# A change to a kernel

A Trainium2 kernel in raw Bass. Each change is traced through the code before it is run; then its result is given, and at the end why.

## The inputs

From the reference program:

~~~python
kernel_name = 'mk_flamingo_gated_d1_seqx_r4_00dab9'
~~~

The reference program's inputs, by name, type and shape:

~~~text
x: float32 [4, 512, 512]
ctx_512: float32 [4, 512, 128]
g_xattn: float32 [1]
g_ffn: float32 [1]
L0_xattn_Wq: float32 [512, 512]
L0_xattn_Wkv_expand: float32 [1024, 128]
L0_xattn_Wout: float32 [512, 512]
L0_ffn_w_gating: float32 [2, 512, 2048]
L0_ffn_w_linear: float32 [2048, 512]
~~~

## The kernel

This version passes the check below. Parts that the changes do not touch are left out, as marked.

~~~python
from contextlib import ExitStack
from itertools import count
import concourse.bass as bass
from concourse import mybir
F32 = mybir.dt.float32
F32R = mybir.dt.float32r
F16 = mybir.dt.float16
BF16 = mybir.dt.bfloat16
FP8 = mybir.dt.float8e4
U16 = mybir.dt.uint16
ALU = mybir.AluOpType
ACT = mybir.ActivationFunctionType
AX = mybir.AxisListType
P = 128
HEADS_IN_GROUP = 4
HD = P // HEADS_IN_GROUP
PARTS = 3 * HD
STACK = PARTS + 2
W_SCALE = -(2.0**-20)
A_SCALE = 2.0**-8
EPS = 1e-5
# ... lines 22 to 30 stand in the diff
    L = ctxT.shape[1]
    F = w_linear.shape[0]
    TT = S // P
    KD = D // P
    GROUPS = D // P
    FT = F // P
    SCALE = float(HD) ** -0.5
    assert L == P and S == 512 and D == 512 and TT == 4 and GROUPS == 4
    MAX_UNITS = [(q, h, 2) for q in (0, 1) for h in (0, 2)] + [(q, h, 1) for q in (2, 3) for h in range(4)]
    NM = len(MAX_UNITS)
    FULL_RATE = 256
    def number(n, g):
        return GROUPS * n + g
    def stack_turn(n, g):
        return 2 * n + g // 2 + 1
# ... lines 46 to 63 stand in the diff
        return c % 3 == 2
    with ExitStack() as stack:
        def sb(name, shape, dt):
            return stack.enter_context(nc.sbuf_tensor(name, shape, dt))
        def sem(name):
            return stack.enter_context(nc.semaphore(name))
# ... lines 70 to 73 left out
        w_down = sb("w_down", [P, FT, D], BF16)
# ... lines 75 to 78 left out
        x_tile = [sb(f"x_tile{i}", [P, D], F32) for i in range(2)]
        hT_hi, hT_lo = (sb(f"hT_{s}", [P, KD, S], F32R) for s in ("hi", "lo"))
        ctx_raw = sb("ctx_raw", [P, S], F32)
        ctx_hi, ctx_lo = (sb(f"ctx_{s}", [P, S], F32R) for s in ("hi", "lo"))
        k_part = [sb(f"k_part_{s}", [P, S], F32R) for s in ("hi", "lo")]
        q_stack = [sb(f"q_stack{i}", [P, HEADS_IN_GROUP, S], F32R) for i in range(2)]
        k_stack = [sb(f"k_stack{i}", [P, HEADS_IN_GROUP, S], F32R) for i in range(2)]
# ... lines 86 to 89 left out
        row_max = sb("row_max", [P, TT * HEADS_IN_GROUP], F32)
        neg_hi, neg_lo = (sb(f"neg_{s}", [TT * HEADS_IN_GROUP, P], F32R) for s in ("hi", "lo"))
        att = sb("att", [P, S], F32)
        attT_hi, attT_lo = (sb(f"attT_{s}", [P, GROUPS, S], F32R) for s in ("hi", "lo"))
        h2T = att[:, :].bitcast(FP8).rearrange("p (k t) -> p k t", k=KD)
        aT = big[:, :].bitcast(F16).rearrange("p (j t) -> p j t", j=FT)
        q_part = [sb(f"q_part_{s}", [P, S], F32R) for s in ("hi", "lo")]
        gelu, y_bf = ([half[:, 256 * i:256 * i + 256].bitcast(BF16) for i in range(2)] for half in q_part)
        w_raw = [x_res[:, i, :] for i in range(TT)]
        w_raw += [w_down[:, 8 + 2 * i:10 + 2 * i, :].rearrange("p j f -> p (j f)").bitcast(F32) for i in range(4)]
# ... lines 100 to 105 stand in the diff
        ones = sb("ones", [P, HD], F32)
        gate_raw = sb("gate_raw", [P, 2], F32)
        gate = sb("gate", [P, 2], F32)
# ... lines 109 to 113 left out
        psum = [stack.enter_context(nc.psum_tensor(f"scoresT{i}", [P, 2, 512], F32)) for i in range(2)]
        work = [stack.enter_context(nc.psum_tensor(f"work{i}", [P, 512], F32)) for i in range(2)]
# ... lines 116 to 118 left out
        consts_ready = sem("consts_ready")
        const_step = sem("const_step")
        ones_ready = sem("ones_ready")
        gates_in = sem("gates_in")
        gates_ready = sem("gates_ready")
# ... lines 124 to 130 stand in the diff
        conv_step_dve = sem("conv_step_dve")
        conv_step_pool = sem("conv_step_pool")
        conv_dve = sem("conv_dve")
        conv_pool = sem("conv_pool")
        x_in = [sem(f"x_in{i}") for i in range(2)]
        x_res_in = sem("x_res_in")
        ctx_in = sem("ctx_in")
        ctx_hi_ready, ctx_lo_ready = sem("ctx_hi_ready"), sem("ctx_lo_ready")
        ln1_moments, ln1_rstd, h1_ready = sem("ln1_moments"), sem("ln1_rstd"), sem("h1_ready")
        h1T_ps, hT_hi_ready, hT_lo_ready = sem("h1T_ps"), sem("hT_hi_ready"), sem("hT_lo_ready")
        k_ps, k_hi_ready, k_lo_ready = sem("k_ps"), sem("k_hi_ready"), sem("k_lo_ready")
        q_ps, q_hi_ready, q_lo_ready = sem("q_ps"), sem("q_hi_ready"), sem("q_lo_ready")
        k_stacked = [sem(f"k_stacked{i}") for i in range(2)]
        q_stacked = [sem(f"q_stacked{i}") for i in range(2)]
        rows_stacked = [sem(f"rows_stacked{i}") for i in range(2)]
        v_ps, v_ready = sem("v_ps"), sem("v_ready")
        max_ps, max_ready, maxT_ps, neg_ready = sem("max_ps"), sem("max_ready"), sem("maxT_ps"), sem("neg_ready")
        scores_ps, exp_ready, tri_ready = sem("scores_ps"), sem("exp_ready"), sem("tri_ready")
        pv_done, inverse_ready, att_ready = sem("pv_done"), sem("inverse_ready"), sem("att_ready")
        attT_hi_ready, attT_lo_ready = sem("attT_hi_ready"), sem("attT_lo_ready")
        proj_ps, x2_ready = sem("proj_ps"), sem("x2_ready")
        ln2_moments, ln2_rstd, h2_ready = sem("ln2_moments"), sem("ln2_rstd"), sem("h2_ready")
        h2T_ps, h2T_ready = sem("h2T_ps"), sem("h2T_ready")
        gate_ps, ff1_ps, gelu_ready, act_ready = sem("gate_ps"), sem("ff1_ps"), sem("gelu_ready"), sem("act_ready")
        y_ps, y_ready, out_ready, out_stored = sem("y_ps"), sem("y_ready"), sem("out_ready"), sem("out_stored")
        block = stack.enter_context(nc.Block())
        held_values = count()
        def wait_apart(queue, semaphore, value):
            if not isinstance(value, int):
                with queue.register(f"{semaphore.name}_{next(held_values)}") as held:
                    queue.reg_mov(held, value)
                    queue.wait_ge(consts_ready, 3)
                    queue.wait_ge(semaphore, held)
                return
            queue.wait_ge(consts_ready, 3)
            queue.wait_ge(semaphore, value)
        def round_chunk(engine, queue, c, step, done):
            kind, a, k, m = chunks[c]
            dst = w_up[:, k, a, 512 * m:512 * m + 512] if kind == "gating" else w_down[:, a, :]
            before = converted_by_dve(c) if is_dve_chunk(c) else c + 1 - converted_by_dve(c)
            raw = w_raw[ring_place(c)]
# ... lines 172 to 183 stand in the diff
                   else w_linear[P * a:P * a + P, :])
            engine.dma_start(w_raw[ring_place(c)], src).then_inc(chunk_in[ring_place(c)], 16)
        @block.sync
        def _(sp):
            def load_x_tile(n, tt):
                sp.dma_start(x_tile[tt % 2][:, :],
                             x[bass.ds(n, 1), P * tt:P * tt + P, :].rearrange("a p d -> (a p) d")
                             ).then_inc(x_in[tt % 2], 16)
            def load_ctx(n):
                sp.dma_start(ctx_raw[:, :], ctxT[bass.ds(n, 1), :, :].rearrange("a p s -> (a p) s")
                             ).then_inc(ctx_in, 16)
            def load_x_res(n):
                sp.dma_start(x_res[:, :, :], x[bass.ds(n, 1), :, :].rearrange("a (t p) d -> (a p) t d", p=P)
                             ).then_inc(x_res_in, 16)
            def to_stack(dst, part, src, done):
                sp.dma_start(dst[HD * part:HD * part + HD, :, :].bitcast(F32), src[:, :].bitcast(F32)
                             ).then_inc(done, 16)
            def stack_keys(n, g):
                dst, done = k_stack[g % 2], k_stacked[g % 2]
                sp.wait_ge(k_hi_ready, number(n, g) + 1)
                to_stack(dst, 0, k_part[0], done)
                to_stack(dst, 1, k_part[0], done)
                sp.wait_ge(k_lo_ready, number(n, g) + 1)
                to_stack(dst, 2, k_part[1], done)
            def stack_queries(n, g):
                dst, done = q_stack[g % 2], q_stacked[g % 2]
                sp.wait_ge(q_hi_ready, number(n, g) + 1)
                to_stack(dst, 0, q_part[0], done)
                to_stack(dst, 2, q_part[0], done)
                sp.wait_ge(q_lo_ready, number(n, g) + 1)
                to_stack(dst, 1, q_part[1], done)
            def stack_rows(n, g):
                for i, part in enumerate((neg_hi, neg_lo)):
                    sp.wait_ge(neg_ready, 2 * number(n, g) + 1 + i)
                    sp.dma_start(q_stack[g % 2][PARTS + i:PARTS + i + 1, :, :].bitcast(F32), part[:, :].bitcast(F32)
# ... lines 219 to 222 left out
            sp.dma_start(wkv_raw, wkvT[:, :]).then_inc(wkv_in, 16)
            sp.dma_start(wq_raw.rearrange("p (k o) -> p k o", k=KD), wqT.rearrange("(k p) o -> p k o", p=P)
                         ).then_inc(wq_in, 16)
            for i, g_in in enumerate((g_xattn, g_ffn)):
                sp.dma_start(gate_raw[:, i:i + 1], g_in.rearrange("(o a) -> o a", o=1).broadcast_to([P, 1])
                             ).then_inc(gates_in, 16)
            for tt in (2, 3):
                sp.wait_ge(h1T_ps, tt - 1)
                load_x_tile(0, tt)
            for c in range(RING - 2):
                if c == RING // 2:
                    sp.wait_ge(w_lo_ready, 1)
                load_chunk(sp, c)
            sp.dma_start(wo_raw.rearrange("p (k o) -> p k o", k=KD), woT.rearrange("(k p) o -> p k o", p=P)
# ... lines 237 to 242 left out
            def batch(n, last):
                first = isinstance(n, int) and n == 0
                if not first:
                    wait_apart(sp, out_stored, 64 * n)
                    load_x_res(n)
                if not last:
                    sp.wait_ge(h2T_ps, TT * n)
                    load_x_tile(n + 1, 0)
                    load_x_tile(n + 1, 1)
                    sp.wait_ge(ctx_lo_ready, n + 1)
                    load_ctx(n + 1)
                for g in range(GROUPS):
                    if g == 1 and not last:
                        for tt in (2, 3):
                            sp.wait_ge(h1T_ps, TT * (n + 1) + tt - 1)
                            load_x_tile(n + 1, tt)
                    if g < 2 or not last:
                        wait_apart(sp, scores_ps, 8 * number(n, g + 1))
                        stack_keys(n, g + 2)
                        stack_queries(n, g + 2)
# ... lines 263 to 271 stand in the diff
                                 x_res[:, tt, :]).then_inc(out_stored, 16)
            batch(0, False)
            with sp.Fori(1, B - 1) as n:
                batch(n, False)
            batch(B - 1, True)
            sp.wait_ge(out_stored, 64 * B)
        @block.tensor
        def _(pe):
            def three_products(dst, pairs, first=True, final=True):
                terms = [(a, b) for s_hi, s_lo, m_hi, m_lo in pairs for a, b in
                         ((s_hi, m_hi), (s_hi, m_lo), (s_lo, m_hi))]
                for i, (a, b) in enumerate(terms):
                    last = nc.tensor.matmul(dst, a, b, start=(first and i == 0),
                                            stop=(final and i == len(terms) - 1))
                return last
            def transpose_h1(n, tt):
                pe.wait_ge(h1_ready, TT * n + tt + 1)
                for k in range(KD):
                    last = nc.tensor.transpose(work[tt % 2][:, P * k:P * k + P], x_tile[tt % 2][:, P * k:P * k + P],
                                               ident[:, :])
                last.then_inc(h1T_ps, 1)
            def project_keys(n, g):
                if g % GROUPS == 0:
                    pe.wait_ge(ctx_hi_ready, n + g // GROUPS + 1)
                    pe.wait_ge(ctx_lo_ready, n + g // GROUPS + 1)
                f = slice(P * (g % GROUPS), P * (g % GROUPS) + P)
                three_products(work[0][:, :], [(wkv_hi[:, f], wkv_lo[:, f], ctx_hi[:, :], ctx_lo[:, :])]
                               ).then_inc(k_ps, 1)
            def project_queries(n, g):
                if g % GROUPS == 0:
                    pe.wait_ge(hT_hi_ready, TT * (n + g // GROUPS + 1))
                    pe.wait_ge(hT_lo_ready, TT * (n + g // GROUPS + 1))
                f = slice(P * (g % GROUPS), P * (g % GROUPS) + P)
                three_products(work[1][:, :], [(wq_hi[:, k, f], wq_lo[:, k, f], hT_hi[:, k, :], hT_lo[:, k, :])
                                               for k in range(KD)]).then_inc(q_ps, 1)
            def project_values(n, tt):
                t = slice(P * tt, P * tt + P)
                three_products(work[tt % 2][:, :],
                               [(ctx_hi[:, t], ctx_lo[:, t], wkv_hi[:, D:2 * D], wkv_lo[:, D:2 * D])]
                               ).then_inc(v_ps, 1)
            def max_unit(n, g, u):
                if u == 0:
                    pe.wait_ge(k_stacked[g % 2], 48 * stack_turn(n, g))
                    pe.wait_ge(q_stacked[g % 2], 48 * stack_turn(n, g))
                if u >= 2:
                    pe.wait_ge(max_ready, NM * number(n, g) + u - 1)
# ... lines 318 to 320 left out
                for i in range(count):
                    dst = work[u % 2][:, width * i:width * i + width]
                    nc.tensor.matmul(dst, q_stack[g % 2][0:PARTS, h0 + i, P * tt:P * tt + P],
                                     k_stack[g % 2][0:PARTS, h0 + i, 0:width], start=True, stop=False)
                    last = nc.tensor.matmul(dst[:, keys - P:keys], ident_bf[:, :], mask_bf[:, :],
                                            start=False, stop=True)
# ... lines 327 to 333 stand in the diff
                if kt == 0 and pair == 0:
                    pe.wait_ge(rows_stacked[g % 2], 32 * stack_turn(n, g))
                if kt == 0 and g == 0:
                    pe.wait_ge(act_ready, 2 * FT * n)
                else:
                    pe.wait_ge(exp_ready, unit - 1)
                for i in range(2):
                    h = 2 * pair + i
                    width = max(S - P * kt, FULL_RATE)
                    last = nc.tensor.matmul(psum[pair][:, i, S - width:S],
# ... lines 344 to 346 left out
            def values_unit(n, g, kt):
                pe.wait_ge(tri_ready, TT * number(n, g) + kt + 1)
                if kt == 0 and g == 0:
                    pe.wait_ge(v_ready, TT * (n + 1))
                    pe.wait_ge(h2T_ready, TT * n)
                elif kt == 0:
                    pe.wait_ge(att_ready, number(n, g))
                for dst, is_sum in ((ps_att, False), (ps_sum, True)):
                    for h in range(HEADS_IN_GROUP):
                        r = slice(HD * h, HD * h + HD)
                        c = HD * (HEADS_IN_GROUP * g + h)
                        last = nc.tensor.matmul(dst[r, P * kt:S], ones[:, :] if is_sum else values[:, kt, c:c + HD],
# ... lines 359 to 361 left out
            def project_out(n, tt, groups):
# ... lines 363 to 365 left out
                last = three_products(work[tt % 2][:, :],
                                      [(attT_hi[:, g, t], attT_lo[:, g, t], wo_hi[:, g, :], wo_lo[:, g, :])
                                       for g in groups], groups[0] == 0, groups[-1] == GROUPS - 1)
                if groups[-1] == GROUPS - 1:
                    last.then_inc(proj_ps, 1)
            def transpose_h2(n, tt):
# ... lines 372 to 374 left out
                else:
                    pe.wait_ge(h2T_ready, TT * n + tt - 1)
                for k in range(KD):
                    last = nc.tensor.transpose(ps_h2T[tt % 2][:, P * k:P * k + P],
                                               x_tile[tt % 2][:, P * k:P * k + P], ident[:, :])
                last.then_inc(h2T_ps, 1)
            def up(n, j):
                if j == 0:
                    pe.wait_ge(h2T_ready, TT * (n + 1))
                for i, ready in ((0, gate_ps), (1, ff1_ps)):
                    if j < 2:
                        wait_apart(pe, exp_ready, 8 * number(n, 4))
                    else:
                        wait_apart(pe, act_ready, 2 * (FT * n + j - 2) + 1)
                    for k in range(KD):
                        last = nc.tensor.matmul(psum[i][:, j % 2, :], w_up[:, k, i, P * j:P * j + P], h2T[:, k, :],
                                                start=(k == 0), stop=(k == KD - 1))
                    last.then_inc(ready, 1)
            def down(n, tt):
# ... lines 394 to 399 stand in the diff
            def slot(n, g, order):
                for what in order:
                    kind, arg = what[0], what[1:]
                    if kind == "S":
                        scores_unit(n, g, int(arg[0]), int(arg[1]))
                    elif kind == "V":
                        values_unit(n, g, int(arg))
                    elif kind == "M":
                        u = int(arg)
                        if u == 0 and g == 1 and "H0" in order:
                            pe.wait_ge(hT_lo_ready, TT * (n + 1) + 1)
                        elif u == 1 and g == 1 and "H0" in order:
                            pe.wait_ge(hT_lo_ready, TT * (n + 1) + 2)
                        elif u == 0 and "K" in order:
# ... lines 414 to 421 stand in the diff
                    elif kind == "H":
                        tt = int(arg)
                        if tt == 0:
# ... lines 425 to 452 stand in the diff
            for tt in range(TT):
                if tt >= 2:
                    pe.wait_ge(hT_lo_ready, tt - 1)
# ... lines 456 to 464 left out
            for tt in range(TT):
                if tt == 0:
                    pe.wait_ge(k_lo_ready, 1)
                elif tt == 1:
                    pe.wait_ge(q_lo_ready, 1)
# ... lines 470 to 472 left out
            for u in range(NM):
                if u < 2:
                    pe.wait_ge(v_ready, 3 + u)
# ... lines 476 to 482 stand in the diff
            def batch(n, last):
                slot(n, 0, SLOT)
                slot(n, 1, SLOT if last else SLOT_1)
                slot(n, 2, [s for s in SLOT if s not in ("K", "Q")] if last else SLOT_2)
                slot(n, 3, [s for s in SLOT_3 if s[0] in "SV"] if last else SLOT_3)
# ... lines 488 to 495 stand in the diff
                for tt in (2, 3):
                    pe.wait_ge(x2_ready, TT * n + tt - 1)
                    project_out(n, tt, range(GROUPS))
                    transpose_h2(n, tt - 2)
                if not last:
# ... lines 501 to 511 stand in the diff
                    if tt >= 2:
                        pe.wait_ge(y_ready, TT * n + tt - 1)
                    elif not last:
# ... lines 515 to 521 left out
        def _(act):
            def copy(dst, src, done):
                nc.scalar.activation(dst, src, ACT.Copy).then_inc(done, 1)
            def split_ctx(n):
                act.wait_ge(ctx_in, 16 * (n + 1))
                copy(ctx_hi[:, :], ctx_raw[:, :], ctx_hi_ready)
            def hT_tile(n, tt):
                act.wait_ge(h1T_ps, TT * n + tt + 1)
                copy(hT_hi[:, :, P * tt:P * tt + P], work[tt % 2][:, :].rearrange("p (k t) -> p k t", k=KD),
                     hT_hi_ready)
            def keys_hi(n, g):
                act.wait_ge(k_ps, number(n, g) + 1)
                if g >= 1:
                    act.wait_ge(k_stacked[(g - 1) % 2], 48 * stack_turn(n, g - 1))
                copy(k_part[0][:, :], work[0][:, :], k_hi_ready)
            def queries_hi(n, g):
                act.wait_ge(q_ps, number(n, g) + 1)
                if g >= 1:
                    act.wait_ge(q_stacked[(g - 1) % 2], 48 * stack_turn(n, g - 1))
                if g == 2:
                    act.wait_ge(out_ready, TT * n)
                copy(q_part[0][:, :], work[1][:, :], q_hi_ready)
            def values_tile(n, tt):
                act.wait_ge(v_ps, TT * n + tt + 1)
                copy(values[:, tt, :], work[tt % 2][:, :], v_ready)
            def exp_unit(n, g, kt, pair):
# ... lines 548 to 551 left out
                nc.scalar.activation(probs[kt % 2][:, 2 * pair:2 * pair + 2, 0:q], psum[pair][:, :, P * kt:S],
                                     ACT.Exp, scale=SCALE).then_inc(exp_ready, 1)
# ... lines 554 to 556 left out
            def h2T_tile(n, tt):
                wait_apart(act, h2T_ps, TT * n + tt + 1)
                nc.scalar.activation(h2T[:, :, P * tt:P * tt + P], ps_h2T[tt % 2][:, :].rearrange("p (k t) -> p k t", k=KD),
                                     ACT.Copy, saturate=False).then_inc(h2T_ready, 1)
            def scale_chunk(group, u):
                if (group, u) not in chunk_after_unit:
                    return
                c = chunk_after_unit[group, u]
# ... lines 565 to 582 stand in the diff
                    hT_tile(n + 1, 3)
                first = isinstance(n, int) and n == 0
                if first:
                    scale_chunk(g + 1, -2)
                if g < 2 or not last:
                    keys_hi(n, g + 2)
                if first:
                    scale_chunk(g + 1, -1)
                if g < 2 or (g == 3 and not last):
                    queries_hi(n, g + 2)
                for kt in range(TT):
                    for pair in range(2):
                        exp_unit(n, g, kt, pair)
                        if first and kt >= 1:
                            for u in UNITS_AFTER[kt, pair]:
                                scale_chunk(g + 1, u)
# ... lines 599 to 617 left out
            scale_chunk(0, -2)
            keys_hi(0, 0)
            scale_chunk(0, -1)
# ... lines 621 to 623 left out
            for u in range(NM):
                scale_chunk(0, u)
# ... lines 626 to 629 left out
            def batch(n, last):
                for g in range(GROUPS):
# ... lines 632 to 636 left out
                attT_part(n, GROUPS - 1)
# ... lines 638 to 644 left out
                for j in range(FT):
                    if j == 0 and not last:
                        wait_apart(act, q_stacked[1], 48 * stack_turn(n, 5))
                    act.wait_ge(gate_ps, FT * n + j + 1)
                    if j >= 2:
# ... lines 650 to 655 stand in the diff
                    if tt >= 2:
                        act.wait_ge(out_ready, TT * n + tt - 1)
                    nc.scalar.activation(y_bf[tt % 2], work[tt % 2][:, :], ACT.Copy,
                                         scale=1.0 / (W_SCALE * A_SCALE)).then_inc(y_ready, 1)
# ... lines 660 to 664 left out
        def _(dve):
            def subtract(dst, a, b, done):
                nc.vector.tensor_tensor(dst, a, b, ALU.subtract).then_inc(done, 1)
            def statistics(src, i, made, before):
                nc.vector.bn_stats(stats[:, i, :], src).then_inc(made, 1)
                wait_apart(dve, made, 2 * before + 1)
                nc.vector.bn_aggr(moments[:, i, :], stats[:, i, :]).then_inc(made, 1)
            def normal(src, dst, i, rstd_made, done, before):
                dve.wait_ge(rstd_made, 2 * before + 2)
                nc.vector.tensor_scalar(dst, src, moments[:, i, 0:1], rstd[:, i:i + 1], ALU.subtract, ALU.mult
                                        ).then_inc(done, 1)
            def statistics_1(n, tt):
                dve.wait_ge(x_in[tt % 2], 16 * (2 * n + tt // 2 + 1))
                statistics(x_tile[tt % 2][:, :], tt % 2, ln1_moments, TT * n + tt)
            def normal_1(n, tt):
                normal(x_tile[tt % 2][:, :], x_tile[tt % 2][:, :], tt % 2, ln1_rstd, h1_ready, TT * n + tt)
            def hT_low(n, tt):
                dve.wait_ge(hT_hi_ready, TT * n + tt + 1)
                t = slice(P * tt, P * tt + P)
                subtract(hT_lo[:, :, t], work[tt % 2][:, :].rearrange("p (k t) -> p k t", k=KD),
                         hT_hi[:, :, t].bitcast(F32), hT_lo_ready)
            def keys_low(n, g):
                dve.wait_ge(k_hi_ready, number(n, g) + 1)
                subtract(k_part[1][:, :], work[0][:, :], k_part[0][:, :].bitcast(F32), k_lo_ready)
            def queries_low(n, g):
                dve.wait_ge(q_hi_ready, number(n, g) + 1)
                subtract(q_part[1][:, :], work[1][:, :], q_part[0][:, :].bitcast(F32), q_lo_ready)
            def max_unit(n, g, u):
# ... lines 693 to 695 left out
                if u == 0 and not (isinstance(n, int) and n == 0 and g == 0):
                    dve.wait_ge(maxT_ps, number(n, g))
                dve.wait_ge(max_ps, NM * number(n, g) + u + 1)
                nc.vector.reduce_max(row_max[:, :].rearrange("p (h t) -> p h t", t=TT)[:, h0:h0 + count, tt],
# ... lines 700 to 706 stand in the diff
                nc.vector.tensor_scalar(neg_hi[:, :], src, -1.0, None, ALU.mult).then_inc(neg_ready, 1)
                dve.wait_ge(neg_ready, 2 * number(n, g) + 1)
                nc.vector.scalar_tensor_tensor(out=neg_lo[:, :], in0=src, scalar=-1.0, in1=neg_hi[:, :].bitcast(F32),
                                               op0=ALU.mult, op1=ALU.subtract).then_inc(neg_ready, 1)
# ... lines 711 to 716 left out
            def add_attention(n, tt):
# ... lines 718 to 720 left out
                nc.vector.scalar_tensor_tensor(out=x_res[:, tt, :], in0=work[tt % 2][:, :], scalar=gate[:, 0:1],
                                               in1=x_res[:, tt, :], op0=ALU.mult, op1=ALU.add).then_inc(x2_ready, 1)
# ... lines 723 to 725 left out
            def normal_2(n, tt):
                if tt >= 2:
                    dve.wait_ge(h2T_ps, TT * n + tt - 1)
                normal(x_res[:, tt, :], x_tile[tt % 2][:, :], tt % 2, ln2_rstd, h2_ready, TT * n + tt)
            def activations(n, j):
                dve.wait_ge(ff1_ps, FT * n + j + 1)
                dve.wait_ge(gelu_ready, FT * n + j + 1)
                nc.vector.scalar_tensor_tensor(out=aT[:, j, :], in0=psum[1][:, j % 2, :], scalar=A_SCALE / W_SCALE,
                                               in1=gelu[j % 2], op0=ALU.mult, op1=ALU.mult).then_inc(act_ready, 1)
                dve.wait_ge(act_ready, 2 * (FT * n + j) + 1)
                bits = aT[:, j, :].bitcast(U16)
                nc.vector.tensor_scalar(bits, bits, BITS_MAGIC, BITS_MAGIC, ALU.add, ALU.subtract
                                        ).then_inc(act_ready, 1)
            def prepare_chunk(group, u):
# ... lines 740 to 746 stand in the diff
                if before >= 0 and is_dve_chunk(before):
# ... lines 748 to 753 stand in the diff
                nc.vector.tensor_scalar(magic, magic, LEAST_MAGIC, None, ALU.max).then_inc(magic_ready, 1)
                if c >= 1 and is_dve_chunk(c - 1):
                    round_chunk(nc.vector, dve, c - 1, conv_step_dve, conv_dve)
                if c == NC - 1 and is_dve_chunk(c):
                    round_chunk(nc.vector, dve, c, conv_step_dve, conv_dve)
            for i in range(2):
                nc.vector.memset(k_stack[i][PARTS:PARTS + 2, :, :].bitcast(F32), 1.0).then_inc(ones_ready, 1)
            for tt in (0, 1):
                statistics_1(0, tt)
            for tt in (0, 1):
                normal_1(0, tt)
            dve.wait_ge(w_hi_ready, 1)
            subtract(wkv_lo[:, :], wkv_raw, wkv_hi[:, :].bitcast(F32), w_lo_ready)
            hT_low(0, 0)
            hT_low(0, 1)
# ... lines 769 to 773 left out
            subtract(wq_lo[:, :, :].rearrange("p k o -> p (k o)"), wq_raw,
                     wq_hi[:, :, :].rearrange("p k o -> p (k o)").bitcast(F32), w_lo_ready)
            hT_low(0, 2)
            hT_low(0, 3)
            prepare_chunk(0, -2)
            keys_low(0, 0)
            prepare_chunk(0, -1)
            queries_low(0, 0)
            for u in range(NM):
                max_unit(0, 0, u)
                prepare_chunk(0, u)
            negated_max(0, 0)
            dve.wait_ge(w_hi_ready, 3)
            subtract(wo_lo[:, :, :].rearrange("p k o -> p (k o)"), wo_raw,
                     wo_hi[:, :, :].rearrange("p k o -> p (k o)").bitcast(F32), w_lo_ready)
            keys_low(0, 1)
# ... lines 790 to 798 stand in the diff
                if g < 2 or not last:
                    keys_low(n, g + 2)
                if first:
                    prepare_chunk(g + 1, -1)
                if g < 2 or not last:
                    queries_low(n, g + 2)
                if g == 1 and not last:
                    hT_low(n + 1, 0)
                    hT_low(n + 1, 1)
                for u in range(NM):
                    if g < 3 or not last:
                        max_unit(n, g + 1, u)
                    if first:
                        prepare_chunk(g + 1, u)
                    for i, u_stats, u_normal in ((0, 2, 5), (1, 6, 9)):
                        if u == u_stats and prepare:
                            statistics_1(n + 1, 2 * g + i)
                        elif u == u_normal and prepare:
# ... lines 817 to 822 stand in the diff
                    slot(n, g, last)
                for first in (0, 2):
                    for tt in (first, first + 1):
                        add_attention(n, tt)
                        statistics_2(n, tt)
                    for tt in (first, first + 1):
# ... lines 829 to 834 stand in the diff
                                                   in1=x_res[:, tt, :], op0=ALU.mult, op1=ALU.add
                                                   ).then_inc(out_ready, 1)
            dve.wait_ge(gates_ready, 1)
# ... lines 838 to 842 left out
        def _(pool):
            def ctx_low(n):
                pool.wait_ge(ctx_hi_ready, n + 1)
                nc.gpsimd.tensor_tensor(ctx_lo[:, :], ctx_raw[:, :], ctx_hi[:, :].bitcast(F32), ALU.subtract
                                        ).then_inc(ctx_lo_ready, 1)
            def inverse_deviation(moments_made, rstd_made, n, tt):
                one = rstd[:, tt % 2:tt % 2 + 1]
                wait_apart(pool, moments_made, 2 * (TT * n + tt) + 2)
                nc.gpsimd.tensor_scalar(one, moments[:, tt % 2, 1:2], EPS, None, ALU.add).then_inc(rstd_made, 1)
                pool.wait_ge(rstd_made, 2 * (TT * n + tt) + 1)
                nc.gpsimd.tensor_tensor(one, one, minus_half[:, :], ALU.pow).then_inc(rstd_made, 1)
            def attT_low(n, g):
                pool.wait_ge(attT_hi_ready, number(n, g) + 1)
                nc.gpsimd.tensor_tensor(attT_lo[:, g, :], att[:, :], attT_hi[:, g, :].bitcast(F32), ALU.subtract
                                        ).then_inc(attT_lo_ready, 1)
            nc.gpsimd.memset(ident[:, :], 0.0).then_inc(const_step, 1)
# ... lines 859 to 862 left out
            nc.gpsimd.affine_select(out=ident[:, :], in_=ident[:, :], compare_op=ALU.not_equal, fill=1.0, base=0,
# ... lines 864 to 867 left out
            nc.gpsimd.tensor_copy(ident_bf[:, :], ident[:, :]).then_inc(consts_ready, 1)
# ... lines 869 to 873 left out
            def convert_chunks(group, units):
                for u in units:
                    if (group, u) in chunk_after_unit and not is_dve_chunk(chunk_after_unit[group, u]):
                        round_chunk(nc.gpsimd, pool, chunk_after_unit[group, u], conv_step_pool, conv_pool)
            convert_chunks(0, range(-2, NM))
            def batch(n, last):
                first = isinstance(n, int) and n == 0
                for g in range(GROUPS):
                    if first:
                        convert_chunks(g + 1, (-2, -1))
                    for kt in range(TT):
                        wait_apart(pool, exp_ready, 8 * number(n, g) + 2 * kt + 2)
                        tile = probs[kt % 2][:, :, 0:P]
                        nc.gpsimd.affine_select(out=tile, in_=tile, compare_op=ALU.is_ge, fill=0.0, base=0,
                                                pattern=[[0, HEADS_IN_GROUP], [1, P]], channel_multiplier=-1
# ... lines 889 to 891 left out
                        if first:
                            convert_chunks(g + 1, ((0, 1), (2, 3, 4), (5, 6, 7), range(8, NM))[kt])
                        if g == 1 and kt == 1 and not last:
                            ctx_low(n + 1)
                        if g < 2 and kt in (1, 2) and not last:
                            inverse_deviation(ln1_moments, ln1_rstd, n + 1, 2 * g + kt - 1)
# ... lines 898 to 903 stand in the diff
            batch(B - 1, True)
def kernel(x, ctx_512, g_xattn, g_ffn, L0_xattn_Wq, L0_xattn_Wkv_expand, L0_xattn_Wout, L0_ffn_w_gating,
           L0_ffn_w_linear):
# ... lines 907 to 910 left out
    def interleave(w):
        rows, cols = w.shape
        w = w.reshape(rows, cols // P, HEADS_IN_GROUP, HD)
        return w.transpose(0, 1, 3, 2).reshape(rows, cols)
    wkvT = _np.asarray(L0_xattn_Wkv_expand).T
    host = {
# ... lines 917 to 920 left out
        "wqT": interleave(_np.asarray(L0_xattn_Wq).T),
        "wkvT": _np.concatenate([interleave(wkvT[:, :wkvT.shape[1] // 2]), wkvT[:, wkvT.shape[1] // 2:]], axis=1),
        "woT": _np.asarray(L0_xattn_Wout).T,
# ... lines 924 to 937 left out
~~~

## The check

Each version is built for the chip and then run in the instruction-level simulator with its race detector on. The run must end, and the outputs must be finite and agree with the reference within bounds. A version can fail by a data race, a semaphore race, a deadlock, NaN or inf, wrong values, a read of memory that it has not written, or a refusal by the build. The simulator fills memory that was never written with NaN and refuses most reads of bytes that still belong to an earlier tile. The race detector takes semaphore waits and drains, with what follows from them, as order. Queue order serves between TensorE's matmuls and transposes, except in the row-tile case below; on another engine it does not order a compute instruction's write after an earlier compute instruction's read, whatever the distance. It also counts as data races, when nothing orders them, two engines on one PSUM bank and 32-partition quadrant, reads included; two matmuls from different row tiles of one tiling mode into one bank and quadrant; and two Pool instructions in which different Q7 cores both read or both write the same 16 partitions, the cores being counted from each operand's start partition. A wait on an engine's compute instruction covers its earlier compute instructions. Most reads of SBUF or PSUM bytes last written under another tensor's name are refused, padding included.

## Change 1, to the kernel above

~~~diff
--- before.py
+++ after.py
@@ -22,9 +22,9 @@
 MASKED = -1.0e30
 LEAST_MAGIC = 1.5 * 2.0**-6
 BITS_MAGIC = 1.5 * 2.0**30
-SLOT = "K Q S00 S01 S10 M0 S11 M1 V0 M2 S20 M3 S21 M4 V1 M5 S30 M6 S31 M7 V2 M8 M9 M10 M11 T V3".split()
-SLOT_1 = "K Q S00 S01 H0 H1 S10 M0 S11 M1 V0 M2 S20 M3 S21 M4 V1 M5 S30 M6 S31 M7 V2 M8 M9 M10 M11 T V3".split()
-SLOT_2 = "H2 H3 K S00 S01 Q S10 M0 S11 M1 V0 M2 S20 M3 S21 M4 V1 M5 S30 M6 S31 M7 V2 M8 M9 M10 M11 T V3".split()
+SLOT = "K Q S00 S01 M0 S10 M1 S11 V0 M2 M3 S20 M4 S21 M5 V1 M6 S30 M7 S31 M8 V2 M9 M10 M11 V3 T".split()
+SLOT_1 = "K Q S00 S01 H0 H1 S10 M0 S11 M1 V0 M2 M3 S20 M4 S21 M5 V1 M6 S30 M7 S31 M8 V2 M9 M10 M11 V3 T".split()
+SLOT_2 = "H2 H3 K S00 S01 Q S10 M0 S11 M1 V0 M2 M3 S20 M4 S21 M5 V1 M6 S30 M7 S31 M8 V2 M9 M10 M11 V3 T".split()
 SLOT_3 = SLOT + ["W0", "W1"]
 def flamingo_layer(nc, x, ctxT, g_xattn, g_ffn, wqT, wkvT, woT, w_gating, w_linear, out):
     B, S, D = x.shape
@@ -46,18 +46,20 @@
     chunks = [("gating", i, k, m) for k in (1, 2, 3, 0) for i in range(2) for m in range(F // 512)]
     chunks += [("linear", j, 0, 0) for j in range(FT)]
     NC = len(chunks)
+    FFN = GROUPS + 1
     places = [(0, u) for u in (-2, -1, 1, 3, 5, 7, 9, 11)]
-    places += [(g + 1, u) for g in range(GROUPS) for u in (-2, -1, *range(2, NM - 2))]
+    places += [(g + 1, u) for g in range(GROUPS) for u in (-2, -1, 2, 4, 6, 7, 9)]
+    LATE = len(places)
+    places += [(FFN, j) for j in range(12)]
     chunk_after_unit = {place: c for c, place in enumerate(places)}
     assert len(chunk_after_unit) == NC
-    RING = 8
-    FIRST_SHORT = NC - RING // 2
+    RING, LATE_RING = 8, 3
     def chunk_before(c):
-        return c - RING // 2 if c >= FIRST_SHORT else c - RING
+        return (c - LATE_RING if c - LATE_RING >= LATE else -1) if c >= LATE else c - RING
     def ring_place(c):
-        return c % (RING // 2) if c >= FIRST_SHORT else c % RING
+        return RING + c % LATE_RING if c >= LATE else c % RING
     def loads_of_chunk(c):
-        return c // RING + (2 if c >= FIRST_SHORT else 1)
+        return (c - LATE) // LATE_RING + 1 if c >= LATE else c // RING + 1
     def converted_by_dve(c):
         return (c + 1) // 3
     def is_dve_chunk(c):
@@ -100,6 +102,10 @@
         w_magic = [big[:, 3584 + 256 * i:3584 + 256 * i + 256].bitcast(BF16) for i in range(2)]
         w_magic.append(sb("w_magic", [P, 512], BF16)[:, :])
         MAGICS = len(w_magic)
+        w_raw += [x_tile[0][:, :], x_tile[1][:, :], ctx_raw[:, :]]
+        w_magic_late = [k_part[i // 2][:, 256 * (i % 2):256 * (i % 2) + 256].bitcast(BF16) for i in range(MAGICS)]
+        def magic_of_chunk(c):
+            return (w_magic_late if c >= LATE else w_magic)[c % MAGICS]
         ident = sb("ident", [P, P], F32)
         ident_bf = sb("ident_bf", [P, P], BF16)
         mask_bf = sb("mask_bf", [P, P], BF16)
@@ -124,7 +130,7 @@
         wq_in, wkv_in, wo_in = sem("wq_in"), sem("wkv_in"), sem("wo_in")
         w_hi_ready = sem("w_hi_ready")
         w_lo_ready = sem("w_lo_ready")
-        chunk_in = [sem(f"chunk_in{i}") for i in range(RING)]
+        chunk_in = [sem(f"chunk_in{i}") for i in range(RING + LATE_RING)]
         magic_step = sem("magic_step")
         magic_ready = sem("magic_ready")
         scaled_ready = sem("scaled_ready")
@@ -172,12 +178,12 @@
             if kind == "gating" and k == 0:
                 queue.wait_ge(w_lo_ready, 3)
             if kind == "linear" and a >= FT // 2:
-                queue.wait_ge(conv_dve, converted_by_dve(NC - RING - 1))
-                queue.wait_ge(conv_pool, NC - RING - converted_by_dve(NC - RING - 1))
+                queue.wait_ge(conv_dve, converted_by_dve(LATE - 1))
+                queue.wait_ge(conv_pool, LATE - converted_by_dve(LATE - 1))
             queue.wait_ge(scaled_ready, c + 1)
-            engine.tensor_tensor(raw, w_magic[c % MAGICS], raw, ALU.add).then_inc(step, 1)
+            engine.tensor_tensor(raw, magic_of_chunk(c), raw, ALU.add).then_inc(step, 1)
             queue.wait_ge(step, before)
-            engine.tensor_tensor(dst, w_magic[c % MAGICS], raw, ALU.subtract).then_inc(done, 1)
+            engine.tensor_tensor(dst, magic_of_chunk(c), raw, ALU.subtract).then_inc(done, 1)
         def load_chunk(engine, c):
             kind, a, k, m = chunks[c]
             src = (w_gating[a, P * k:P * k + P, 512 * m:512 * m + 512] if kind == "gating"
@@ -263,9 +269,18 @@
                     if g < 3 or not last:
                         stack_rows(n, g + 1)
                 if first:
-                    sp.wait_ge(conv_dve, converted_by_dve(NC - 1))
-                    sp.wait_ge(conv_pool, NC - converted_by_dve(NC - 1))
+                    sp.wait_ge(conv_dve, converted_by_dve(LATE - 1))
+                    sp.wait_ge(conv_pool, LATE - converted_by_dve(LATE - 1))
                     load_x_res(n)
+                    sp.wait_ge(h2T_ps, TT)
+                    sp.wait_ge(ctx_lo_ready, 2)
+                    for c in range(LATE, NC):
+                        before = chunk_before(c)
+                        if before >= 0 and is_dve_chunk(before):
+                            sp.wait_ge(conv_dve, converted_by_dve(before))
+                        elif before >= 0:
+                            sp.wait_ge(conv_pool, before + 1 - converted_by_dve(before))
+                        load_chunk(sp, c)
                 for tt in range(TT):
                     sp.wait_ge(out_ready, TT * n + tt + 1)
                     sp.dma_start(out[bass.ds(n, 1), P * tt:P * tt + P, :].rearrange("a p d -> (a p) d"),
@@ -327,7 +342,8 @@
                 last.then_inc(max_ps, 1)
             def transpose_max(n, g):
                 pe.wait_ge(max_ready, NM * number(n, g) + NM)
-                nc.tensor.transpose(work[1][0:TT * HEADS_IN_GROUP, 0:P], row_max[:, :], ident[:, :]
+                pe.wait_ge(exp_ready, 8 * number(n, g))
+                nc.tensor.transpose(psum[1][0:TT * HEADS_IN_GROUP, 0, 0:P], row_max[:, :], ident[:, :]
                                     ).then_inc(maxT_ps, 1)
             def scores_unit(n, g, kt, pair):
                 unit = 8 * number(n, g) + 2 * kt + pair
@@ -394,6 +410,10 @@
                 for j in range(FT):
                     if tt == 0:
                         pe.wait_ge(act_ready, 2 * (FT * n + j) + 2)
+                        if isinstance(n, int) and n == 0:
+                            c = NC - FT + j
+                            pe.wait_ge(conv_dve, converted_by_dve(c))
+                            pe.wait_ge(conv_pool, c + 1 - converted_by_dve(c))
                     last = nc.tensor.matmul(work[tt % 2][:, :], aT[:, j, P * tt:P * tt + P], w_down[:, j, :],
                                             start=(j == 0), stop=(j == FT - 1))
                 last.then_inc(y_ps, 1)
@@ -414,8 +434,8 @@
                             pe.wait_ge(k_lo_ready, number(n, g + 3))
                         elif u == 1 and "K" in order:
                             pe.wait_ge(q_lo_ready, number(n, g + 3))
-                        elif u == 1:
-                            pe.wait_ge(neg_ready, 2 * number(n, g + 1))
+                        elif u < 2:
+                            pe.wait_ge(max_ready, NM * number(n, g + 1))
                         max_unit(n, g + 1, u)
                     elif kind == "T":
                         transpose_max(n, g + 1)
@@ -425,28 +445,30 @@
                             pe.wait_ge(k_lo_ready, number(n, 4))
                         elif tt == 1:
                             pe.wait_ge(q_lo_ready, number(n, 4))
-                        elif tt == 3:
-                            pe.wait_ge(neg_ready, 2 * number(n, g + 1))
+                        else:
+                            pe.wait_ge(max_ready, NM * number(n, g + 1))
                         transpose_h1(n + 1, tt)
                     elif kind == "K":
-                        if g == 0:
-                            pe.wait_ge(y_ready, TT * n)
-                            pe.wait_ge(k_lo_ready, number(n, 2))
+                        if g == 0 and isinstance(n, int) and n == 0:
+                            pe.wait_ge(k_lo_ready, 2)
+                        elif g == 0:
+                            pe.wait_ge(y_ready, TT * n - 1)
                         elif g == 2:
                             pe.wait_ge(hT_lo_ready, TT * (n + 1) + 3)
                         project_keys(n, g + 2)
                     elif kind == "Q":
-                        if g == 0:
-                            pe.wait_ge(q_lo_ready, number(n, 2))
+                        if g == 0 and isinstance(n, int) and n == 0:
+                            pe.wait_ge(q_lo_ready, 2)
+                        elif g == 0:
+                            pe.wait_ge(y_ready, TT * n)
                         elif g == 2:
                             pe.wait_ge(hT_lo_ready, TT * (n + 1) + 4)
                         else:
-                            pe.wait_ge(neg_ready, 2 * number(n, g + 1))
+                            pe.wait_ge(max_ready, NM * number(n, g + 1))
                         project_queries(n, g + 2)
                     elif kind == "W":
                         tt = int(arg)
-                        if tt == 1:
-                            pe.wait_ge(neg_ready, 2 * number(n, 5))
+                        pe.wait_ge(max_ready, NM * number(n, 5))
                         project_values(n + 1, tt)
             pe.wait_ge(consts_ready, 3)
             pe.wait_ge(ones_ready, 2)
@@ -476,7 +498,6 @@
                 max_unit(0, 0, u)
             transpose_max(0, 0)
             project_keys(0, 1)
-            pe.wait_ge(neg_ready, 2)
             project_queries(0, 1)
             pe.wait_ge(w_hi_ready, 3)
             pe.wait_ge(w_lo_ready, 3)
@@ -488,8 +509,6 @@
                 for tt in range(2):
                     if not last:
                         pe.wait_ge(v_ready, TT * (n + 1) + 1 + tt)
-                    elif tt == 1:
-                        pe.wait_ge(neg_ready, 2 * number(n, 4))
                     project_out(n, tt, range(GROUPS - 1))
                 for tt in range(2):
                     project_out(n, tt, [GROUPS - 1])
@@ -501,11 +520,12 @@
                     for tt in (2, 3):
                         pe.wait_ge(x2_ready, TT * n + tt + 1)
                         project_values(n + 1, tt)
+                pe.wait_ge(neg_ready, 2 * number(n, 4 if last else 5))
                 transpose_h2(n, 2)
                 transpose_h2(n, 3)
                 if isinstance(n, int) and n == 0:
-                    pe.wait_ge(conv_dve, converted_by_dve(NC - 1))
-                    pe.wait_ge(conv_pool, NC - converted_by_dve(NC - 1))
+                    pe.wait_ge(conv_dve, converted_by_dve(LATE - 1))
+                    pe.wait_ge(conv_pool, LATE - converted_by_dve(LATE - 1))
                 for j in range(FT):
                     up(n, j)
                 for tt in range(TT):
@@ -565,18 +585,16 @@
                 act.wait_ge(magic_ready, c + 1)
                 raw = w_raw[ring_place(c)]
                 nc.scalar.activation(raw, raw, ACT.Copy, scale=-W_SCALE).then_inc(scaled_ready, 1)
-                coming = c + 2 if c + 2 >= FIRST_SHORT else c + RING - 2
-                if c + 2 >= FIRST_SHORT or coming < FIRST_SHORT:
-                    if coming < NC:
-                        before = chunk_before(coming)
-                        if before >= 0:
-                            if is_dve_chunk(before):
-                                act.wait_ge(conv_dve, converted_by_dve(before))
-                            else:
-                                act.wait_ge(conv_pool, before + 1 - converted_by_dve(before))
-                        load_chunk(nc.scalar, coming)
-            UNITS_AFTER = {(1, 0): (0,), (1, 1): (1, 2), (2, 0): (3,), (2, 1): (4, 5), (3, 0): (6,),
-                           (3, 1): range(7, NM)}
+                coming = c + RING - 2
+                if coming < LATE:
+                    before = chunk_before(coming)
+                    if before >= 0 and is_dve_chunk(before):
+                        act.wait_ge(conv_dve, converted_by_dve(before))
+                    elif before >= 0:
+                        act.wait_ge(conv_pool, before + 1 - converted_by_dve(before))
+                    load_chunk(nc.scalar, coming)
+            UNITS_AFTER = {(1, 0): (0,), (1, 1): (1, 2, 3), (2, 0): (4,), (2, 1): (5, 6), (3, 0): (7,),
+                           (3, 1): range(8, NM)}
             def slot(n, g, last):
                 if g == 2 and not last:
                     hT_tile(n + 1, 2)
@@ -650,6 +668,8 @@
                         act.wait_ge(act_ready, 2 * (FT * n + j - 2) + 1)
                     nc.scalar.activation(gelu[j % 2], psum[0][:, j % 2, :], ACT.Gelu_apprx_tanh,
                                          scale=1.0 / W_SCALE).then_inc(gelu_ready, 1)
+                    if isinstance(n, int) and n == 0:
+                        scale_chunk(FFN, j)
                 nc.scalar.activation(table_loader[:, 1:2], gate[:, 0:1], ACT.Exp)
                 for tt in range(TT):
                     act.wait_ge(y_ps, TT * n + tt + 1)
@@ -700,7 +720,7 @@
                                      work[u % 2][:, 0:count * width].rearrange("p (h k) -> p h k", h=count)[:, :, 0:keys],
                                      AX.X).then_inc(max_ready, 1)
             def negated_max(n, g):
-                src = work[1][0:TT * HEADS_IN_GROUP, 0:P]
+                src = psum[1][0:TT * HEADS_IN_GROUP, 0, 0:P]
                 dve.wait_ge(maxT_ps, number(n, g) + 1)
                 if not (isinstance(n, int) and n == 0 and g == 0):
                     dve.wait_ge(rows_stacked[(g - 1) % 2], 32 * stack_turn(n, g - 1))
@@ -740,7 +760,7 @@
                 if (group, u) not in chunk_after_unit:
                     return
                 c = chunk_after_unit[group, u]
-                magic = w_magic[c % MAGICS]
+                magic = magic_of_chunk(c)
                 raw = w_raw[ring_place(c)]
                 dve.wait_ge(chunk_in[ring_place(c)], 16 * loads_of_chunk(c))
                 before = c - MAGICS
@@ -748,6 +768,8 @@
                     dve.wait_ge(conv_dve, converted_by_dve(before))
                 elif before >= 0:
                     dve.wait_ge(conv_pool, before + 1 - converted_by_dve(before))
+                if c == LATE:
+                    dve.wait_ge(k_stacked[1], 48 * stack_turn(0, 5))
                 nc.vector.tensor_scalar(magic.bitcast(U16), raw.bitcast(U16)[:, 1::2],
                                         0x7F80, 0x40, ALU.bitwise_and, ALU.bitwise_or).then_inc(magic_step, 1)
                 dve.wait_ge(magic_step, c + 1)
@@ -790,9 +812,6 @@
             queries_low(0, 1)
             def slot(n, g, last):
                 prepare = g < 2 and not last
-                if g == 2 and not last:
-                    hT_low(n + 1, 2)
-                    hT_low(n + 1, 3)
                 first = isinstance(n, int) and n == 0
                 if first:
                     prepare_chunk(g + 1, -2)
@@ -817,6 +836,9 @@
                             normal_1(n + 1, 2 * g + i)
                 if g < 3 or not last:
                     negated_max(n, g + 1)
+                if g == 1 and not last:
+                    hT_low(n + 1, 2)
+                    hT_low(n + 1, 3)
                 divide(n, g)
             def batch(n, last):
                 for g in range(GROUPS):
@@ -829,6 +851,8 @@
                         normal_2(n, tt)
                 for j in range(FT):
                     activations(n, j)
+                    if isinstance(n, int) and n == 0:
+                        prepare_chunk(FFN, j)
                 for tt in range(TT):
                     dve.wait_ge(y_ready, TT * n + tt + 1)
                     nc.vector.scalar_tensor_tensor(out=x_res[:, tt, :], in0=y_bf[tt % 2], scalar=gate[:, 1:2],
@@ -898,6 +922,8 @@
                 attT_low(n, GROUPS - 1)
                 for tt in range(TT):
                     inverse_deviation(ln2_moments, ln2_rstd, n, tt)
+                if first:
+                    convert_chunks(FFN, range(FT))
             batch(0, False)
             with pool.Fori(1, B - 1) as n:
                 batch(n, False)
~~~

### Trace

1. Hunks in order.
   - SLOT orders: M units move earlier, and T comes after V3.
   - `places`: 7 per group, `LATE`, 12 FFN places, ring helpers with 8+3 places.
   - New raw places: x_tile[0], x_tile[1], ctx_raw. New magics in k_part.
   - `chunk_in` grows to 11 semaphores.
   - `round_chunk`: waits use LATE, operand is `magic_of_chunk`.
   - SP batch 0: waits for conv of LATE-1, then loads late chunks.
   - `transpose_max` moves from work[1] to psum[1] bank 0, with an exp_ready wait.
   - `down`: per-chunk conv waits for n = 0.
   - PE work-buffer waits change from neg_ready to max_ready, and Q at g == 0 after batch 0 from q_lo_ready to y_ready. A neg_ready wait is added before transpose_h2(n,2), and the conv waits before `up` now use LATE-1.
   - ACT: early loads only up to LATE, new UNITS_AFTER, scale_chunk(FFN, j) after gelu.
   - DVE: negated_max source moves, prepare_chunk gains a k_stacked wait at c == LATE, hT_low(2,3) moves to the end of slot 1, prepare_chunk(FFN, j) follows activations.
   - Pool: convert_chunks(FFN, ...) at the end of batch 0.

2. Counts. NM = 4 + 8 = 12. The old places number 8 + 4*(2+8) = 48 = NC. Chunks number 8*(F/512) + F/128, so F = 2048 and FT = 16. The new places number 8 + 4*7 = 36, so LATE = 36, and 12 more give 48. The assert holds. Chunks 32 to 47 are linear rows 0 to 15, and the late ones are rows 4 to 15.

3. Does the maximum's new home in psum[1] bank 0 collide? The write waits `exp_ready, 8 * number(n, g)`, which covers every exp of the preceding slot. DVE reads it in negated_max. The next writer is S01, queued behind S00, which waits `rows_stacked[g % 2], 32 * stack_turn(n, g)`. SP issues those rows only after neg_ready. For the FFN, PE waits `neg_ready, 2 * number(n, 4 if last else 5)` before transpose_h2(n,2), hence before `up`. The bank is ordered.

4. Is work[1] free for project_queries(0,1) without the removed neg_ready wait? Its last reader is max unit 11, and transpose_max(0,0) in front waits max_ready for all 12. That closes it. For g = 0 in later batches, K waits y_ready 4n-1, whose third tile is work[0], and Q waits 4n for work[1]. Both match.

5. Late raw places. x_tile was last read by transpose_h2, and SP waits `h2T_ps, TT`, all four of batch 0. ctx_raw was last read by ctx_low(1), and SP waits `ctx_lo_ready, 2`. The next loads into them come in batch 1 behind out_stored 64, which follows y tiles whose matmuls waited for every conversion up to c = 47. The bytes are ordered.

6. Late magics. k_part holds key group number 5 until its stacking ends. stack_turn(0,5) = 2 + 1 = 3, giving 144 on k_stacked[1], and DVE waits for it at c == LATE. The next keys_hi waits for a K issued after `down`. No overlap here. The U16 view of a BF16 bitcast of k_part has the same form as w_magic.

7. When does each DVE chunk get converted? `is_dve_chunk` is c % 3 == 2. The conversion sits in prepare_chunk, one chunk late: `if c >= 1 and is_dve_chunk(c - 1): round_chunk(nc.vector, dve, c - 1, ...)`. Only the very last chunk is handled in its own call: `if c == NC - 1 and is_dve_chunk(c)`. The diff leaves both lines alone. Trips: c = 2 is rounded while preparing 3, and c = 32 while preparing 33. Chunk 35 is 35 % 3 == 2, a DVE chunk, so it is rounded while preparing 36.

8. Where is 36 prepared? Group 4 takes places 29 to 35: units -2, -1, 2, 4, 6, 7, 9. Unit 9 is c = 35. Units 10 and 11 have no place and return. Chunk 36 is place (FFN, 0), called by `prepare_chunk(FFN, j)` after `activations(n, j)` with j = 0. Before that call the DVE has rounded 2, 5, ..., 32, so conv_dve stands at 11.

9. Who waits for chunk 35? converted_by_dve(35) = 36 // 3 = 12. PE, before `for j in range(FT): up(n, j)`, has `pe.wait_ge(conv_dve, converted_by_dve(LATE - 1))`, which needs 12. DVE's activations(0,0) begins with `dve.wait_ge(ff1_ps, FT * n + j + 1)`, which needs 1, and ff1_ps is incremented only inside `up`. So PE waits for DVE's 12th conversion, and DVE sits in front of it waiting for PE's first up product. This is a cycle.

10. Could it stop even sooner? SP in batch 0 also waits `sp.wait_ge(conv_dve, converted_by_dve(LATE - 1))` before `load_x_res(n)`. The residual is read by DVE's add_attention as `in1=x_res[:, tt, :]`, placed before the FFN loop. Its wait on x_res_in is in left-out lines, but the load it needs is behind the same missing twelfth conversion. So DVE most likely stops already in add_attention, and otherwise at activations.

11. Can another path raise conv_dve to 12? Pool raises only conv_pool, and its convert_chunks skips DVE chunks. In the old code the wait was for 16, and chunk 47 was covered by the `NC - 1` case. That case does not apply to LATE - 1 = 35. No inserted line in the diff rounds 35 earlier.

12. Remaining places. `down` waits for c = 32 + j, where c = 47 needs 16 and 32, and both are reachable if the FFN ran. DVE, ACT and Pool in the late chunks form no cycle of their own: gelu j, activation j, magic 36+j, scale 36+j, then rounding. hT_low(n+1, 2) before divide(n,1) depends on ACT's hT_tile at the start of slot 2. The position of attT_part is left out, so nothing rests on it.

13. Weighing: the psum move, the late raw places and the k_part magics close at their waits. The off-by-one chunk hand-over does not. Chunk 35's rounding is queued behind work that needs its semaphore, on every schedule, in batch 0. No race was found on the way there. The forecast is a hang, with SP and PE waiting for conv_dve 12 while it stays at 11.

Verdict before the run: it deadlocks (chance of passing: 3 in 100).

### Result

The version deadlocked.

~~~text
DeadlockException: Deadlock detected!
simulate(): machine quiescent with 8 timeline(s) still parked — deadlock:
  Core 0: DVE waits for SP, SP waits for DVE.
  The program has branches, so an instruction said to be still to come may never run.
  Core 0: DVE is stuck at I-5145 (EventSemaphore, just before kernel.py:741): x_res_in (Sem130) is 0 and must be >= 16. SP I-170 (DMACopy, kernel.py:202) would add 16, but comes 1 instruction after I-169, where SP is stuck; 2 more instructions would add to it.
  Core 0: SP is stuck at I-169 (EventSemaphore, just before kernel.py:202): conv_dve (Sem126) is 11 and must be >= 12. DVE I-5197 (TensorTensor, kernel.py:186) would add 1, but comes 30 instructions after I-5145, where DVE is stuck; 4 more instructions would add to it.
  Core 0: PE is stuck at I-1154 (EventSemaphore, just before kernel.py:299): x2_ready (Sem167) is 0 and must be >= 1. DVE I-5146 (TensorScalarPtr, kernel.py:741) would add 1, but comes 1 instruction after I-5145, where DVE is stuck; 11 more instructions would add to it.
  Core 0: ACT is stuck at I-3948 (Activation, kernel.py:579): h2T_ps (Sem171) is 0 and must be >= 1. PE I-1172 (Matmult, kernel.py:394) would add 1, but comes 17 instructions after I-1154, where PE is stuck; 11 more instructions would add to it.
  Core 0: PL is stuck at I-6474 (TensorScalarPtr, kernel.py:875): ln2_moments (Sem168) is 0 and must be >= 2. DVE I-5148 (BNStats, kernel.py:689) would add 1, but comes 2 instructions after I-5145, where DVE is stuck; 23 mo
~~~

## Trying a fix

Steps 7 to 10 found it: SP I-169 needs conv_dve 12 and reads 11, DVE I-5145 waits in front of I-5197 for x_res_in 16. The repair must round chunk `LATE - 1` in its own `prepare_chunk` call, exactly once, which serves every waiter.

~~~diff
--- before.py
+++ after.py
@@ -775,7 +775,7 @@
                 dve.wait_ge(magic_step, c + 1)
                 nc.vector.tensor_scalar(magic, magic, LEAST_MAGIC, None, ALU.max).then_inc(magic_ready, 1)
-                if c >= 1 and is_dve_chunk(c - 1):
+                if c >= 1 and c != LATE and is_dve_chunk(c - 1):
                     round_chunk(nc.vector, dve, c - 1, conv_step_dve, conv_dve)
-                if c == NC - 1 and is_dve_chunk(c):
+                if c in (LATE - 1, NC - 1) and is_dve_chunk(c):
                     round_chunk(nc.vector, dve, c, conv_step_dve, conv_dve)
             for i in range(2):
~~~

Chunk 35 is now rounded at unit 9 of group 4, so conv_dve reaches 12 before add_attention, and the `c != LATE` term keeps the total at 16. The new DVE wait for scaled_ready 36 needs ACT past exp unit (3, 1), whose S31 stands before M9, so no cycle appears. The late chunks in the FFN have not yet run; their loads, magics and counts close on paper, but a hidden race there remains the main risk. Chance of passing: 87 in 100.

The patched version passed the check.

The run passed, so the cycle is gone and no deadlock or race shows in the late chunks; a chip was not tried. The patch cures the fault and keeps the whole change. It gives up the one-call lag for chunk 35: DVE waits for ACT's scaling at unit 9. The cause's "must round chunk `LATE - 1` in its own `prepare_chunk` call" is too strong: a call of `round_chunk` after group 4, before `add_attention`, would also stand ahead of the wait.

## Why change 1 failed

The rule comes from the code, and the message confirms it: a wait cannot be met by an increment queued behind an instruction that depends on what the waiter does after that wait. In the passing kernel every chunk had its place before the attention add, the wait was for `NC - 1`, and that chunk was rounded in its own call. The Trainium skill's page on debugging hangs lists unsatisfiable semaphore waits as a cause, so a chip would hang too (not run).

The trace in hindsight. The forecast of a deadlock was right. Steps 7 to 9 decided it: the late hand-over, conv_dve at 11 and the need for 12. Step 10 found the cycle of SP and DVE that the message names; its x_res_in wait rested on left-out lines, and the result confirms it.

Step 13 is false in "with SP and PE waiting for conv_dve 12": only SP is stuck there, while PE is stuck earlier on x2_ready, 0 of 1. Step 9's cycle of PE and DVE stands in the code but is not reached.

The patched version keeps the new psum[1] home, the late raw places, the k_part magics and the moved hT_low, and it passed, so the check found no fault in what steps 3 to 6 and 12 argued, the unseen place of attT_part included. No run tested these parts alone.

To carry over. When a pipelined hand-over finishes item c - 1 in the call for item c, and a change moves item c behind a later phase, check that the finish of the last item before the split is not queued behind anything that depends on work held by a wait for its count. Finishing it in its own call is one way.
